# A change to a kernel

A Trainium2 kernel in raw Bass. Each change is traced through the code before it is run; then its result is given, and at the end why.

## The inputs

From the reference program:

~~~python
kernel_name = 'mk_adaln_d2_jaxref_r8_ba14d4'
~~~

The reference program's inputs, by name, type and shape:

~~~text
L0_attn_x: float32 [32, 256, 128]
L0_attn_Wq: float32 [128, 128]
L0_attn_Wk: float32 [128, 128]
L0_attn_Wv: float32 [128, 128]
L0_attn_Wo: float32 [128, 128]
L0_attn_ln_g: float32 [128]
L0_attn_ln_b: float32 [128]
L0_attn_head_scales: float32 [8]
L0_attn_head_dirs: float32 [8, 3]
L0_ffn_gate_w: bfloat16 [32, 128]
L0_ffn_bias: float32 [32]
L0_ffn_W1: bfloat16 [32, 128, 64]
L0_ffn_W3: bfloat16 [32, 128, 64]
L0_ffn_W2: bfloat16 [32, 64, 128]
L0_ffn_sw1: bfloat16 [64, 128]
L0_ffn_sw3: bfloat16 [64, 128]
L0_ffn_sw2: bfloat16 [128, 64]
L0_c: float32 [32, 128]
L0_wmod: float32 [128, 768]
L1_attn_Wk: float32 [128, 128]
L1_attn_bk: float32 [128]
L1_attn_Wq: float32 [128, 128]
L1_attn_bq: float32 [128]
L1_attn_Wv: float32 [128, 128]
L1_attn_bv: float32 [128]
L1_attn_Wbeta: float32 [16, 128]
L1_attn_bbeta: float32 [16]
L1_attn_conv_k: float32 [128, 4]
L1_attn_conv_q: float32 [128, 4]
L1_attn_conv_v: float32 [128, 4]
L1_attn_rms_w: float32 [8]
L1_attn_Wout: float32 [128, 128]
L1_attn_bout: float32 [128]
L1_ffn_norm_scale: float32 [128]
L1_ffn_w_router: float32 [8, 128]
L1_ffn_w_up: float32 [8, 704, 128]
L1_ffn_w_down: float32 [8, 128, 352]
L1_c: float32 [32, 128]
L1_wmod: float32 [128, 768]
~~~

## The kernel

This version passes the check below. Parts that the changes do not touch are left out, as marked.

~~~python
from contextlib import ExitStack
import numpy as np
import concourse.bass as bass
from concourse import mybir
F32 = mybir.dt.float32
BF16 = mybir.dt.bfloat16
U32 = mybir.dt.uint32
ALU = mybir.AluOpType
ACT = mybir.ActivationFunctionType
AX = mybir.AxisListType
B, T, D = 32, 256, 128
N = B * T
LN_EPS = 1e-5
RMS_EPS = 1e-6
CH = 512
# ... lines 16 to 26 left out
E1, HID, K1 = 8, 352, 2
# ... lines 28 to 56 left out
    at = 128 * np.arange(T // 128)[None, :] + p[:, None] + 1.0
# ... lines 58 to 75 left out
    at, out = 0, {}
# ... lines 77 to 93 left out
    def sems(self, names, tag=""):
        made = {n: self.nc.alloc_semaphore(f"{self.name}_{n}{tag}") for n in names.split()}
        self.taken += made.values()
        return Named(made)
# ... lines 98 to 160 left out
RC = CH // SLOT
class Rstd:
    STEPS = 7
# ... lines 164 to 182 left out
def load_phase(nc, dram, g):
    SIDE = PAR * TILES
    LAST = NCH // PAR - 1
    ROOT = Rstd.STEPS
    with Scope(nc, "load") as s:
        rows = s.sb("rows", [128, 4, PAR, TILES, D])
        unit = s.sb("unit", [128, PAR, TILES, D])
# ... lines 190 to 197 left out
        shift = s.sb("shift", [128, 2, 2 * SIDE])
# ... lines 199 to 207 left out
        both = range(PAR)
# ... lines 209 to 269 left out
        def _(act):
# ... lines 271 to 282 left out
            def norm2(i):
                run = i + 1
                act.wait_ge(c.shift, run + 1)
                for par in both:
# ... lines 287 to 289 left out
                    for r in range(TILES):
                        j = SIDE + par * TILES + r
                        last = nc.scalar.activation(unit2[:, par, r, :], token[par][:, 128 * r:128 * r + 128], ACT.Identity,
                                                    scale=y[:, run % 2, j:j + 1], bias=shift[:, run % 2, j:j + 1])
                    last.then_inc(k[par].unit2, 1)
            def affine(i):
                for par in both:
                    act.wait_ge(k[par].by_channel2, i + 1)
                    nc.scalar.activation(g.xnT[:, cols(i, par)], channel2[par][:, :], ACT.Identity,
                                         scale=ln[:, 0:1], bias=ln[:, 1:2]).then_inc(k[par].xn, 1)
# ... lines 300 to 308 left out
        def _(dve):
# ... lines 310 to 321 left out
            def roots(run, first, done):
                some = slice(first, 2 * SIDE)
                dve.wait_ge(c.stats, done)
                if run > 0:
                    dve.wait_ge(c.shift, run)
                for j in range(first, 2 * SIDE):
                    last = nc.vector.bn_aggr(moments[:, j, :], stats[:, j, :])
                last.then_inc(c.moments, 1)
                dve.wait_ge(c.moments, run + 1)
                nc.vector.tensor_scalar(v[:, some], moments[:, some, 1], LN_EPS, None, ALU.add).then_inc(c.v, 1)
                dve.wait_ge(c.v, run + 1)
                if run > 1:
                    for par in both:
                        dve.wait_ge(k[par].unit, min(run + 1, LAST + 1))
                        dve.wait_ge(k[par].unit2, run - 1)
                root = y[:, run % 2, some]
                nc.vector.tensor_scalar(root.bitcast(mybir.dt.int32), v[:, some].bitcast(mybir.dt.int32),
                                        -0.5, Rstd.MAGIC, ALU.mult, ALU.add).then_inc(c.guess, 1)
                dve.wait_ge(c.guess, run + 1)
                refine_roots(nc, dve, root, t[:, some], v[:, some], c.newton, ROOT * run)
                dve.wait_ge(c.newton, ROOT * (run + 1))
                nc.vector.scalar_tensor_tensor(shift[:, run % 2, some], moments[:, some, 0], -1.0, root, ALU.mult, ALU.mult)\
                    .then_inc(c.shift, 1)
# ... lines 345 to 386 left out
def attention_phase(nc, dram, g):
    with Scope(nc, "attn") as s:
# ... lines 389 to 513 left out
        def _(act):
            act.wait_ge(k.cleared, 2)
            def geo_exps(b, par, gr):
# ... lines 517 to 519 left out
                for n in range(1, KB):
                    nc.scalar.activation(p_geo[:, gr, EARLY_OFF[n]:EARLY_OFF[n + 1]],
                                         kp_wide[:, par, gr, 0:n, :].rearrange("p n i -> p (n i)"), ACT.Exp,
                                         scale=geo_cols[:, par, 0, n, gr:gr + 1], bias=geo_cols[:, par, 1, n, gr:gr + 1])
# ... lines 524 to 749 left out
class Chain:
    def __init__(self, eng, sem, per, it):
        self.eng, self.sem, self.per, self.it, self.n = eng, sem, per, it, 0
    def __call__(self, ins, wait=True):
# ... lines 754 to 758 left out
    def done(self):
        self.eng.wait_ge(self.sem, self.per * self.it + self.n)
TILES = CH // 128
ROW = D + E0
def route_phase(nc, dram, g):
    SIDE = PAR * TILES
    CHOICES = SIDE * K0
    LAST = NCH // PAR - 1
# ... lines 767 to 769 left out
    with Scope(nc, "route") as s:
        gate_w = s.sb("gate_w", [128, E0], BF16)
        gate_wf = s.sb("gate_wf", [128, E0])
        bias = s.sb("bias", [128, E0])
        iota = s.sb("iota", [128, CAP], BF16)
        before = s.sb("before", [128, 128], BF16)
# ... lines 776 to 779 left out
        unit = s.sb("unit", [128, PAR * CH])
        turned_var = s.sb("turned_var", [128, PAR * RC, SLOT])
        root_v = s.sb("root_v", [128, PAR * RC])
        root_y = s.sb("root_y", [128, PAR * RC])
        root_t = s.sb("root_t", [128, PAR * RC])
        inv = s.sb("inv", [128, PAR * CH])
        rows = s.sb("rows", [128, 2, SIDE, ROW])
# ... lines 787 to 805 left out
        mid = s.ps("mid", (128, PAR * CH))
# ... lines 807 to 813 left out
        STEPS = 2 * SIDE + 11
        MASKED = 2 * SIDE + 5
        ROOT = Rstd.STEPS
# ... lines 817 to 840 left out
        def _(pe):
# ... lines 842 to 863 left out
            def count(i):
# ... lines 865 to 901 left out
        def _(act):
# ... lines 903 to 906 left out
            def modulate(i):
                act.wait_ge(c.unit, i + 1)
                for j in range(PAR * BPC):
                    b = i * (PAR * BPC) + j
                    last = nc.scalar.activation(g.xnT[:, bass.ds(b * T, T)], unit[:, j * T:(j + 1) * T], ACT.Identity,
                                                scale=g.mod[:, 0, 4, bass.ds(b, 1)], bias=g.mod[:, 0, 3, bass.ds(b, 1)])
# ... lines 913 to 924 left out
            def weigh(i):
                at = i % 2
# ... lines 927 to 974 left out
            nc.vector.tensor_copy(before[:, :], g.t("before")).then_inc(c.consts, 1)
# ... lines 976 to 1073 left out
def experts_phase(nc, dram, g):
    LAST = E0 // PAR - 1
    AHEAD = 8
    with Scope(nc, "exp") as s:
# ... lines 1078 to 1085 left out
        rows = s.sb("rows", [128, E0 * ROW])
# ... lines 1087 to 1126 left out
        def _(pe):
# ... lines 1128 to 1134 left out
            def make_up(i):
# ... lines 1136 to 1138 left out
                for half in range(2):
                    for par in range(PAR):
                        at = (half * PAR + par) * 128
# ... lines 1142 to 1233 left out
def project_phase(nc, dram, g):
    LEAD = CONV - 1
    HEADS = H1
    SUMS = PAR * TILES * HEADS
    ROOT = Rstd.STEPS
    SIDE = PAR * TILES
    RING = 4
    with Scope(nc, "proj") as s:
# ... lines 1242 to 1244 left out
        bias = s.sb("bias", [128, 4])
        taps = s.sb("taps", [128, 3, CONV])
        last_bias = s.sb("last_bias", [128, 3])
        rows = s.sb("rows", [128, PAR, 2, TILES, D])
# ... lines 1249 to 1251 left out
        root_y = s.sb("root_y", [128, SIDE + 2 * SUMS])
        root_t = s.sb("root_t", [128, SIDE + 2 * SUMS])
        shift = s.sb("shift", [128, PAR * TILES])
        unit = s.sb("unit", [128, PAR, TILES, D])
# ... lines 1256 to 1266 left out
        sums = s.ps("sums", (128, 512))
# ... lines 1268 to 1274 left out
        LAST = NCH // PAR - 1
        cols = lambda i, par: bass.ds(i * (PAR * CH) + par * CH, CH)
        both = range(PAR)
# ... lines 1278 to 1409 left out
        def _(act):
            act.wait_ge(c.wide, 2)
            act.wait_ge(c.zeroed, 1)
            def norm(i):
                act.wait_ge(c.shift, i + 1)
                for par in both:
# ... lines 1416 to 1418 left out
                    for r in range(TILES):
                        j = par * TILES + r
                        last = nc.scalar.activation(unit[:, par, r, :], front[par][:, 128 * r:128 * r + 128], ACT.Identity,
                                                    scale=root_y[:, j:j + 1], bias=shift[:, j:j + 1])
                    last.then_inc(k[par].unit, 1)
            def modulate(i):
                for par in both:
# ... lines 1426 to 1428 left out
                    for j in range(BPC):
                        b = i * (PAR * BPC) + par * BPC + j
                        last = nc.scalar.activation(h3[:, par, j * T:(j + 1) * T], front[par][:, j * T:(j + 1) * T],
                                                    ACT.Identity, scale=g.mod[:, 1, 1, bass.ds(b, 1)],
                                                    bias=g.mod[:, 1, 0, bass.ds(b, 1)])
                    last.then_inc(k[par].modulated, 1)
            def pads(i, n):
                for par in both:
# ... lines 1437 to 1446 left out
                    nc.scalar.activation(kept[n][:, cols(i, par)], result[:, :], ACT.Identity, scale=taps[:, n, LEAD:CONV],
                                         bias=last_bias[:, n:n + 1])\
# ... lines 1449 to 1478 left out
            def tap_values(i):
                for tap in range(LEAD):
                    for par in both:
# ... lines 1482 to 1485 left out
                        nc.scalar.activation(tapped[:, use % RING], pad[:, par, 2, :, tap:tap + T], ACT.Copy,
                                             scale=taps[:, 2, tap:tap + 1]).then_inc(c.tapped, 1)
# ... lines 1488 to 1508 left out
        def _(dve):
# ... lines 1510 to 1535 left out
            def roots(run, norm, lengths):
                some = slice(0 if norm is not None else SIDE, SIDE + 2 * SUMS if lengths is not None else SIDE)
                if norm is not None:
                    dve.wait_ge(c.moments, norm + 1)
                    nc.vector.tensor_scalar(root_v[:, 0:SIDE], moments[:, :, 1], LN_EPS, None, ALU.add).then_inc(c.norm_v, 1)
                    dve.wait_ge(c.norm_v, norm + 1)
                if lengths is not None:
                    for par in both:
                        dve.wait_ge(k[par].sums0, lengths + 1)
                        dve.wait_ge(k[par].sums1, lengths + 1)
                    if lengths > 0:
                        dve.wait_ge(c.length, 3 * lengths)
                    nc.vector.tensor_scalar(root_v[:, SIDE:], sums[:, 0:2 * SUMS], 1e-30, None, ALU.max).then_inc(c.own, 1)
                    dve.wait_ge(c.own, lengths + 1)
                nc.vector.tensor_scalar(root_y[:, some].bitcast(mybir.dt.int32), root_v[:, some].bitcast(mybir.dt.int32),
                                        -0.5, Rstd.MAGIC, ALU.mult, ALU.add).then_inc(c.guess, 1)
                dve.wait_ge(c.guess, run + 1)
                refine_roots(nc, dve, root_y[:, some], root_t[:, some], root_v[:, some], c.newton, ROOT * run)
                dve.wait_ge(c.newton, ROOT * (run + 1))
                if norm is not None:
                    nc.vector.scalar_tensor_tensor(shift[:, :], moments[:, :, 0], -1.0, root_y[:, 0:SIDE], ALU.mult, ALU.mult)\
                        .then_inc(c.shift, 1)
            def convolve(i, n):
                for tap in range(LEAD):
                    for par in both:
                        done = (k[par].conv0, k[par].conv1)[n]
                        if tap == 0:
                            dve.wait_ge((k[par].padded0, k[par].padded1)[n], i + 1)
                        else:
                            dve.wait_ge(done, LEAD * i + tap)
                        out = kept[n][:, cols(i, par)].rearrange("p (b t) -> p b t", t=T)
                        nc.vector.scalar_tensor_tensor(out, pad[:, par, n, :, tap:tap + T], taps[:, n, tap:tap + 1], out,
                                                       ALU.mult, ALU.add).then_inc(done, 1)
            def invert(i):
# ... lines 1570 to 1572 left out
                nc.vector.tensor_tensor(flat, root_v[:, SIDE:], root_y[:, SIDE:], ALU.mult).then_inc(c.length, 1)
# ... lines 1574 to 1579 left out
                nc.vector.tensor_tensor(queries, queries, g.t("inv_weight_t")[:, None, :]
                                        .to_broadcast([128, HEADS * PAR * BPC, T // 128]), ALU.mult).then_inc(c.inv_made, 1)
            def scale(i, n, par):
# ... lines 1583 to 1609 left out
        def _(pool):
            def sum_rows(i):
                for par in both:
                    pool.wait_ge(k[par].rows_in, 32 * (i + 1))
                    nc.gpsimd.tensor_tensor(rows[:, par, 0], rows[:, par, 0], rows[:, par, 1], ALU.add).then_inc(k[par].summed, 1)
# ... lines 1615 to 1636 left out
            def values(i):
                for par in both:
                    pool.wait_ge(k[par].sig, i + 1)
                    v = g.vT[:, cols(i, par)]
                    nc.gpsimd.tensor_tensor(v, sig[:, par, :], v, ALU.mult).then_inc(k[par].v_part, 1)
                for par in both:
                    pool.wait_ge(k[par].v_part, i + 1)
                    pool.wait_ge(k[par].rate, i + 1)
                    v = g.vT[:, cols(i, par)]
                    nc.gpsimd.tensor_tensor(v, v, rate[:, i % 2, par, :], ALU.mult).then_inc(k[par].v_done, 1)
# ... lines 1647 to 1655 left out
def delta_phase(nc, dram, g):
# ... lines 1657 to 1661 left out
    QUAD = 4
# ... lines 1663 to 1668 left out
    with Scope(nc, "delta") as s:
        W = s.sb("W", [128, RING, DH1, B])
        sW = s.sb("sW", [128, RING, COLS])
        A = s.sb("A", [128, 8, COLS])
# ... lines 1673 to 1679 left out
        k = s.sems("zeroed product overlap cut less pairs_ready b_in v_in scaled A m3 out_made evac")
        by_half = [s.sems("m1 u m2 W", h) for h in range(2)]
# ... lines 1682 to 1707 left out
        def _(pe):
# ... lines 1709 to 1715 left out
            def values(i, pp, h):
                group = 2 * i + pp // 4
                if pp % 4 == 0 and h == 0:
                    pe.wait_ge(k.v_in, group + 1)
                moving = v_own[:, group % AHEAD, :, 2 * (pp % 4):2 * (pp % 4) + 2, some(h)].rearrange("p d t b -> p t d b")
                nc.tensor.matmul(corrections(h, pp % 2), g.t("same_head"), moving, start=True, stop=False)
# ... lines 1722 to 1753 left out
        def _(act):
            def rates(i, group):
# ... lines 1756 to 1759 left out
                nc.scalar.activation(b_ps[group % 2][:, 0:GT * B].rearrange("p (t b) -> p t b", b=B),
                                     by_token(g.bT, first, GT), ACT.Copy).then_inc(k.b_in, 1)
            def own_values(group, d):
# ... lines 1763 to 1765 left out
                ins = nc.scalar.activation(v_own[:, group % AHEAD, d], by_token(g.vT, GT * group, GT), ACT.Copy,
                                           scale=g.t("less_own")[:, d:d + 1])
                if d == DH1 - 1:
                    ins.then_inc(k.v_in, 1)
            def scale(step):
# ... lines 1771 to 1773 left out
                nc.scalar.activation(sW[:, step % RING, :], W[:, step % RING].rearrange("p d b -> p (d b)"), ACT.Copy,
                                     scale=g.t("step")[:, bass.ds(step, 1)]).then_inc(k.scaled, 1)
# ... lines 1776 to 1807 left out
        def _(dve):
# ... lines 1809 to 1832 left out
            def change(i, pp, h):
                pair = 8 * i + pp
                dve.wait_ge(by_half[h].u, pair + 1)
                key = by_token(g.kT, 2 * pair, 2)[:, :, None, some(h)].to_broadcast([128, 2, DH1, HALF])
# ... lines 1837 to 1869 left out
        def _(pool):
# ... lines 1871 to 1877 left out
            def body(i):
                for t in range(BODY):
# ... lines 1880 to 1886 left out
                    if t % QUAD == QUAD - 1:
# ... lines 1888 to 1892 left out
                        sums = A[:, first:first + QUAD].rearrange("p t (d b) -> p t d b", d=DH1)
                        query = by_token(g.qT, step - (QUAD - 1), QUAD)[:, :, None, :].to_broadcast([128, QUAD, DH1, B])
                        nc.gpsimd.tensor_tensor(m3[:, t // QUAD % 2], sums, query, ALU.mult).then_inc(k.m3, 1)
            bodies(pool, body)
def mix_phase(nc, dram, g):
    I32 = mybir.dt.int32
    HEADS = H1
    SIDE = PAR * TILES
    ROOT = Rstd.STEPS
    RMS, NORM, HEAD = slice(0, SIDE), slice(SIDE, 2 * SIDE), slice(2 * SIDE, 2 * SIDE + SIDE * HEADS)
    ROUTE = 17
    MASKED = 14
# ... lines 1905 to 1910 stand in the diff
        per_channel = s.sb("per_channel", [128, 3])
        sq = s.sb("sq", [128, 2, PAR, CH])
# ... lines 1913 to 1915 left out
        root_y = s.sb("root_y", [128, 2, HEAD.stop])
        root_t = s.sb("root_t", [128, HEAD.stop])
        shift = s.sb("shift", [128, 2, SIDE])
# ... lines 1919 to 1921 left out
        mixed = s.sb("mixed", [128, PAR, CH])
        unit = s.sb("unit", [128, PAR, TILES, D])
        h4 = s.sb("h4", [128, PAR, CH])
        rows = s.sb("rows", [128, 2, PAR, TILES, K1, ROW1])
        ids = s.sb("ids", [128, N // 128, K1], U32)
        slot = s.sb("slot", [128, N // 128 * K1], U32)
# ... lines 1928 to 1937 left out
        before = s.sb("before", [128, 128], BF16)
# ... lines 1939 to 1941 left out
        best = s.sb("best", [128, SIDE, K1])
# ... lines 1943 to 1945 left out
        onehot = s.sb("onehot", [128, SIDE, K1, E1])
        mask = s.sb("mask", [128, SIDE + 1, E1], BF16)
        less = s.sb("less", [128, SIDE, E1 + K1])
        ex = s.sb("ex", [128, SIDE, E1 + K1])
        total = s.sb("total", [128, SIDE])
        place = s.sb("place", [128, SIDE, E1])
        own = s.sb("own", [128, SIDE, K1, E1])
        place_of = s.sb("place_of", [128, SIDE, K1])
        base = s.sb("base", [128, E1])
        mid = [s.ps(f"mid{par}") for par in range(PAR)]
        front = [s.ps(f"front{par}") for par in range(PAR)]
# ... lines 1957 to 1973 stand in the diff
                sp.dma_start(dst, dram[name]).then_inc(c.w_in, 16)
            sp.dma_start(g.keptT[:, 0:PAR * CH], g.x_kept[:, 0:PAR * CH]).then_inc(c.x_first, 16)
# ... lines 1976 to 1989 left out
        def _(pe):
            pe.wait_ge(c.w_ready, 2)
            pe.wait_ge(c.consts, 5)
# ... lines 1993 to 2000 stand in the diff
                        first = par * TILES + r
                        last = nc.tensor.matmul(head_sums[:, first:first + 128 - SIDE + 1:SIDE], sq[:, 0, par, 128 * r:128 * r + 128],
                                                g.t("same_head")[:, 0:128:DH1], start=True, stop=True)
                last.then_inc(c.heads, 1)
            def narrow(i):
# ... lines 2006 to 2011 stand in the diff
                for par in both:
                    if i > 0:
                        pe.wait_ge(k[par].mixed, i)
                    for r in range(TILES):
                        last = nc.tensor.matmul(mid[par][:, 128 * r:128 * r + 128], pick[:, par * TILES + r, :], inv_t[:, :],
                                                start=True, stop=True)
                    last.then_inc(k[par].wide, 1)
            def project_out(i, par):
                pe.wait_ge(k[par].on, i + 1)
                nc.tensor.matmul(mid[par][:, :], w_out[:, :], on[:, par, :], start=True, stop=True).then_inc(k[par].out_made, 1)
# ... lines 2022 to 2030 left out
            def channels(i, par):
                pe.wait_ge(k[par].unit, i + 1)
                for r in range(TILES):
                    last = nc.tensor.transpose(front[par][:, 128 * r:128 * r + 128], unit[:, par, r, :], g.t("ident"))
                last.then_inc(k[par].by_channel, 1)
            def router_and_rows(i):
                if i > 0:
                    pe.wait_ge(c.counted, i)
                for par in both:
                    pe.wait_ge(k[par].modulated, i + 1)
                    if i > 0:
                        pe.wait_ge(k[par].rows_read, i)
# ... lines 2043 to 2048 left out
            def sum_rows(i):
                if i > 0:
                    pe.wait_ge(c.sums_read, i)
                for par in both:
                    pe.wait_ge(k[par].sq2, i + 1)
                    for r in range(TILES):
                        j = par * TILES + r
                        last = nc.tensor.matmul(row_sums[:, j:j + 1], sq[:, 1, par, 128 * r:128 * r + 128],
                                                g.t("ones")[:, 0:1], start=True, stop=True)
                last.then_inc(c.row_sums, 1)
            def count(i):
# ... lines 2060 to 2065 left out
                nc.tensor.matmul(counts, before[:, :], flat, start=True, stop=False)
                for d in range(1, SIDE + 1):
                    last = nc.tensor.matmul(counts[:, d * E1:WIDTH], ones[:, :], flat[:, 0:WIDTH - d * E1],
# ... lines 2069 to 2089 stand in the diff
                    back(b + 1)
                if 0 <= b <= LAST:
                    sum_rows(b)
# ... lines 2093 to 2099 stand in the diff
                for par in both:
                    nc.scalar.activation(sq[:, 0, par, :], g.vT[:, cols(i, par)], ACT.Square).then_inc(k[par].sq0, 1)
            def narrow(i):
# ... lines 2103 to 2106 left out
                nc.scalar.activation(inv_t[:, :], narrow_ps, ACT.Copy).then_inc(c.narrow_out, 1)
            def norm(i):
                act.wait_ge(c.shift, i + 1)
                for par in both:
                    act.wait_ge(k[par].by_token, i + 1)
                    if i > 0:
                        act.wait_ge(k[par].by_channel, i)
# ... lines 2114 to 2121 stand in the diff
                if i > 0:
                    act.wait_ge(k[par].x_added, i)
                nc.scalar.activation(mixed[:, par, :], mid[par][:, :], ACT.Identity, bias=per_channel[:, 1:2])\
                    .then_inc(k[par].mixed, 1)
            def modulate(i, par):
# ... lines 2127 to 2130 left out
                for j in range(BPC):
                    b = i * (PAR * BPC) + par * BPC + j
                    last = nc.scalar.activation(h4[:, par, j * T:(j + 1) * T], front[par][:, j * T:(j + 1) * T],
                                                ACT.Identity, scale=g.mod[:, 1, 4, bass.ds(b, 1)],
                                                bias=g.mod[:, 1, 3, bass.ds(b, 1)])
                last.then_inc(k[par].modulated, 1)
            def square(i):
                if i > 0:
                    act.wait_ge(c.row_sums, i)
                for par in both:
                    act.wait_ge(k[par].modulated, i + 1)
# ... lines 2142 to 2157 stand in the diff
                nc.scalar.activation(ex[:, :, :], less[:, :, :], ACT.Exp).then_inc(c.exp, 1)
            def scale_up(n):
                if n == 0:
                    act.wait_ge(c.up_in, 16)
                some = g.w_up[:, n * (2 * E1 // PIECES):(n + 1) * (2 * E1 // PIECES), :]
# ... lines 2163 to 2168 stand in the diff
                if 0 <= b <= LAST:
                    norm(b)
# ... lines 2171 to 2179 left out
                if b >= 1:
                    copy_rows(b - 1, 1)
# ... lines 2182 to 2189 stand in the diff
            nc.vector.tensor_scalar(w_out[:, :], w_out[:, :], per_channel[:, 0:1], None, ALU.mult).then_inc(c.w_ready, 1)
            nc.vector.tensor_scalar(router[:, :], router[:, :], per_channel[:, 2:3], None, ALU.mult).then_inc(c.w_ready, 1)
            nc.vector.tensor_copy(before[:, :], g.t("before")).then_inc(c.consts, 1)
# ... lines 2193 to 2198 left out
            def roots(run, heads, norm, rms):
                some = slice(RMS.start if rms is not None else NORM.start if norm is not None else HEAD.start,
                             HEAD.stop if heads is not None else NORM.stop if norm is not None else RMS.stop)
                now = run % 2
                if run > 0:
                    dve.wait_ge(c.newton, ROOT * run)
                if rms is not None:
                    dve.wait_ge(c.row_sums, rms + 1)
                    nc.vector.tensor_scalar(root_v[:, RMS], row_sums, 1.0 / D, RMS_EPS, ALU.mult, ALU.add).then_inc(c.sums_read, 1)
                    dve.wait_ge(c.sums_read, rms + 1)
                if norm is not None:
                    dve.wait_ge(c.moments, norm + 1)
                    nc.vector.tensor_scalar(root_v[:, NORM], moments[:, :, 1], LN_EPS, None, ALU.add).then_inc(c.norm_v, 1)
                    dve.wait_ge(c.norm_v, norm + 1)
                if heads is not None:
                    dve.wait_ge(c.heads, heads + 1)
                    nc.vector.tensor_scalar(root_v[:, HEAD], head_sums, 1.0 / DH1, RMS_EPS, ALU.mult, ALU.add)\
                        .then_inc(c.heads_read, 1)
                    dve.wait_ge(c.heads_read, heads + 1)
# ... lines 2218 to 2227 stand in the diff
                dve.wait_ge(c.guess, run + 1)
                refine_roots(nc, dve, y, root_t[:, some], root_v[:, some], c.newton, ROOT * run)
                dve.wait_ge(c.newton, ROOT * (run + 1))
                if norm is not None:
                    nc.vector.scalar_tensor_tensor(shift[:, now, :], moments[:, :, 0], -1.0, root_y[:, now, NORM], ALU.mult, ALU.mult)\
                        .then_inc(c.shift, 1)
            def scale_heads(i):
                for par in both:
                    dve.wait_ge(k[par].wide, i + 1)
                    if i > 0:
                        dve.wait_ge(k[par].out_made, i)
                    nc.vector.tensor_tensor(on[:, par, :], mid[par][:, :], g.vT[:, cols(i, par)], ALU.mult).then_inc(k[par].on, 1)
            def add_mixed(i):
                dve.wait_ge(c.x_first if i == 0 else c.x_rest, 16)
                for par in both:
                    dve.wait_ge(k[par].mixed, i + 1)
                    for j in range(BPC):
                        b = i * (PAR * BPC) + par * BPC + j
                        x = g.keptT[:, bass.ds(b * T, T)]
                        last = nc.vector.scalar_tensor_tensor(x, mixed[:, par, j * T:(j + 1) * T],
                                                              g.mod[:, 1, 2, bass.ds(b, 1)], x, ALU.mult, ALU.add)
                    last.then_inc(k[par].x_added, 1)
# ... lines 2250 to 2269 left out
            def choose(i):
                then = Chain(dve, c.route, ROUTE, i)
# ... lines 2272 to 2278 stand in the diff
                    then(nc.vector.tensor_tensor(tied[:, :, :], scores[:, :, :], best[:, :, n:n + 1].to_broadcast([128, SIDE, E1]),
                                                 ALU.is_equal))
                    then(nc.vector.tensor_tensor(tied[:, :, :], tied[:, :, :], from_end[:, None, :].to_broadcast([128, SIDE, E1]),
                                                 ALU.mult))
                    if n == 0:
                        if i > 0:
                            dve.wait_ge(c.exp, i)
                        then(nc.vector.tensor_tensor(less[:, :, 0:E1], scores[:, :, :], best[:, :, 0:1].to_broadcast([128, SIDE, E1]),
                                                     ALU.subtract), wait=False)
                    then(nc.vector.tensor_reduce(first[:, :], tied[:, :, :], AX.X, ALU.max))
                    then(nc.vector.tensor_tensor(onehot[:, :, n, :], tied[:, :, :], first[:, :, None].to_broadcast([128, SIDE, E1]),
# ... lines 2290 to 2293 left out
                then(nc.vector.tensor_tensor(less[:, :, E1:E1 + K1], best[:, :, :], best[:, :, 0:1].to_broadcast([128, SIDE, K1]),
# ... lines 2295 to 2297 left out
                with nc.allow_low_precision(reason="sums of one-hot rows are 0 or 1"):
                    then(nc.vector.tensor_tensor(mask[:, 0:SIDE, :], onehot[:, :, 0, :], onehot[:, :, 1, :], ALU.add), wait=False)
                return then
            def rank(i):
# ... lines 2302 to 2304 left out
                nc.vector.tensor_tensor(place[:, :, :], counts[:, 0:SIDE * E1].rearrange("p (j e) -> p j e", e=E1),
                                        base[:, None, :].to_broadcast([128, SIDE, E1]), ALU.add).then_inc(c.placed, 1)
                dve.wait_ge(c.placed, i + 1)
                nc.vector.tensor_tensor(base[:, :], base[:, :], counts[:, SIDE * E1:(SIDE + 1) * E1], ALU.add).then_inc(c.counted, 1)
                nc.vector.tensor_tensor(own[:, :, :, :], onehot[:, :, :, :], place[:, :, None, :].to_broadcast([128, SIDE, K1, E1]),
# ... lines 2310 to 2314 left out
            def share(i, then):
# ... lines 2316 to 2318 left out
                then(nc.vector.tensor_tensor(g.gate1[:, tiles(i), :], ex[:, :, E1:E1 + K1], total[:, :, None].to_broadcast([128, SIDE, K1]),
                                             ALU.mult))
            def tile_table():
# ... lines 2322 to 2330 left out
                table(nc.vector.tensor_tensor(past[:, :, :], g.t("iota")[:, :, None].to_broadcast([128, TILES1, E1]),
                                              ends[:, None, :].to_broadcast([128, TILES1, E1]), ALU.is_ge))
                table(nc.vector.tensor_reduce(of_tile[:, :], past[:, :, :], AX.X, ALU.add))
                table(nc.vector.tensor_scalar(g.tile_expert[:, :], of_tile[:, :], E1 - 1.0, None, ALU.min), wait=False)
# ... lines 2335 to 2351 stand in the diff
                    statistics(b + 1)
                if 0 <= b <= LAST:
                    skip(b)
        @block.gpsimd
        def _(pool):
# ... lines 2357 to 2360 left out
            nc.gpsimd.memset(rows[:, :, :, :, :, D + 1:ROW1].rearrange("p a b j n w -> p (a b j n) w"), 0.0).then_inc(c.ids_made, 1)
# ... lines 2362 to 2364 left out
                .then_inc(c.ids_made, 1)
            pool.wait_ge(c.filled, 1)
            pool.wait_ge(c.ids_made, 3)
            nc.gpsimd.tensor_scalar(fill[:, :, D:D + 1].bitcast(U32), fill_id[:, :, None], float(K1 * N), None, ALU.add)\
                .then_inc(c.filled, 1)
# ... lines 2370 to 2377 stand in the diff
                nc.gpsimd.tensor_copy(slot[:, first * K1:(first + SIDE) * K1], place_of[:, :, :].rearrange("p j c -> p (j c)"))\
                    .then_inc(c.slots, 1)
                pool.wait_ge(c.named, i + 1)
                pool.wait_ge(c.slots, i + 1)
                for par in both:
                    pool.wait_ge(k[par].rows_read, i + 1)
# ... lines 2384 to 2398 stand in the diff
    AHEAD = 2
    BEHIND = 2
    WIDE = P * 128
    with Scope(nc, "ffn") as s:
# ... lines 2403 to 2409 left out
        ring = [s.sems("loaded sent", n) for n in range(RING)]
        padded = s.sems("padded").padded
        k = [s.sems("w_val w_gate turned x_copied gate val sg hid down y", par) for par in range(2)]
        block = s.block()
        @block.sync
        def _(sp):
            for n in range(TILES1):
                row = nc.sync.value_load(g.tile_row[0:1, n:n + 1], min_val=0, max_val=E1 * CAP1 + (E1 - 1) * 128)
                if n >= RING:
                    sp.wait_ge(ring[n % RING].sent, 16 * (n // RING))
                sp.dma_start(xg[:, n % RING, :], g.rows1[bass.ds(row, 128), :]).then_inc(ring[n % RING].loaded, 16)
        @block.gpsimd
        def _(pool):
            for n in range(TILES1):
                pool.wait_ge(k[n % 2].y, n // 2 + 1)
                nc.gpsimd.indirect_dma_start(g.choice_rows, bass.IndirectOffsetOnAxis(xg[:, n % RING, D:D + 1].bitcast(U32), 0),
                                             y[:, n % RING, :], None).then_inc(ring[n % RING].sent, 16)
            for u in range(RING):
                pool.wait_ge(ring[u].sent, 16 * ((TILES1 - 1 - u) // RING + 1))
# ... lines 2429 to 2470 left out
        def _(act):
            def copy_x(n):
# ... lines 2473 to 2476 left out
                nc.scalar.activation(xgT[:, n % 4, :], x_ps[par][:, 0:128], ACT.Copy).then_inc(k[par].x_copied, 1)
            def bring_gate(n):
# ... lines 2479 to 2481 left out
                nc.scalar.activation(w_up[:, n % 4, 1, 0:HID], g.w_up[:, bass.ds(e * 2 + 1, 1), :].rearrange("c o h -> c (o h)"),
                                     ACT.Copy).then_inc(k[n % 2].w_gate, 1)
# ... lines 2484 to 2498 left out
        def _(dve):
# ... lines 2500 to 2514 left out
            def output(n):
                par = n % 2
                dve.wait_ge(k[par].down, n // 2 + 1)
                if n >= RING:
                    dve.wait_ge(ring[n % RING].sent, 16 * (n // RING))
# ... lines 2520 to 2529 left out
def combine_phase(nc, dram, g, out):
    with Scope(nc, "comb") as s:
        rows = s.sb("rows", [128, PAR, K1, TILES, D])
        part = s.sb("part", [128, PAR, K1, TILES, D])
        mixed = s.sb("mixed", [128, PAR, TILES, D])
        y = s.sb("y", [128, PAR, CH])
        done = s.sb("done", [128, PAR, TILES, D])
        by_channel = [s.ps(f"by_channel{par}") for par in range(PAR)]
        by_row = [s.ps(f"by_row{par}") for par in range(PAR)]
        k = [s.sems("in0 in1 part0 part1 mixed turned y back copied out", par) for par in range(PAR)]
# ... lines 2540 to 2542 left out
        both = range(PAR)
        by_tile = lambda ap: ap.rearrange("(r p) c -> p r c", p=128)
        @block.sync
        def _(sp):
            for i in range(0, NCH // PAR):
                for par in both:
                    sp.wait_ge(k[par].part0, i)
                    sp.wait_ge(k[par].part1, i)
                    for c, sem in enumerate((k[par].in0, k[par].in1)):
                        sp.dma_start(rows[:, par, c], by_tile(g.choice_rows[cols(i, par, c * N), :])).then_inc(sem, 16)
        @block.tensor
        def _(pe):
            for i in range(0, NCH // PAR):
                for par in both:
                    pe.wait_ge(k[par].mixed, i + 1)
# ... lines 2558 to 2569 left out
        def _(act):
            for i in range(0, NCH // PAR):
# ... lines 2572 to 2576 left out
                for par in both:
                    act.wait_ge(k[par].copied, i + 1)
                    act.dma_start(by_tile(out_rows[cols(i, par), :]), done[:, par]).then_inc(k[par].out, 16)
# ... lines 2580 to 2582 left out
        def _(dve):
            for i in range(0, NCH // PAR):
# ... lines 2585 to 2590 left out
                for par in both:
# ... lines 2592 to 2594 left out
                    nc.vector.tensor_tensor(mixed[:, par], part[:, par, 0], part[:, par, 1], ALU.add).then_inc(k[par].mixed, 1)
# ... lines 2596 to 2648 left out
def build(nc, dram, out):
# ... lines 2650 to 2652 left out
    with ExitStack() as ctx:
# ... lines 2654 to 2661 left out
        g.mod = ctx.enter_context(nc.sbuf_tensor("mod", [128, 2, 6, B], F32))
# ... lines 2663 to 2665 left out
        g.rows = nc.dram_tensor("rows", (N + CAP, ROW), F32, kind="Internal").ap()
# ... lines 2667 to 2702 left out
~~~

## The check

Each version is built for the chip and then run in the instruction-level simulator with its race detector on. The run must end, and the outputs must be finite and agree with the reference within bounds. A version can fail by a data race, a semaphore race, a deadlock, NaN or inf, wrong values, a read of memory that it has not written, or a refusal by the build. The simulator fills memory that was never written with NaN and refuses most reads of bytes that still belong to an earlier tile.

## Change 1, to the kernel above

~~~diff
--- before.py
+++ after.py
@@ -1905,6 +1905,7 @@
     FAR = -3.0e38
     LAST = NCH // PAR - 1
     PIECES = 4
+    FLIGHT = 3
     with Scope(nc, "mix") as s:
         w_out = s.sb("w_out", [128, D])
         router = s.sb("router", [128, E1])
@@ -1957,17 +1958,19 @@
         rowt = [s.ps(f"rowt{par}") for par in range(PAR)]
         small = s.ps("small")
         sums = s.ps("sums")
-        head_sums, narrow_ps, row_sums = sums[:, 0:128], sums[:, 128:256], sums[:, 256:256 + SIDE]
+        head_sums, narrow_ps, row_sums = sums[:, 0:128], mid[0][:, 0:128], sums[:, 256:256 + SIDE]
         logits, counts = small[:, 0:SIDE * E1], small[:, SIDE * E1:(2 * SIDE + 1) * E1]
         c = s.sems("w_in w_ready x_first x_rest up_in up_scaled down_in consts picks region filled spare_in fills_in table ids_made"
                    " heads heads_read row_sums sums_read norm_v guess newton shift stats moments narrow narrow_out"
                    " logits scored route mask placed counted owned ranked exp named slots")
         k = [s.sems("sq0 wide on out_made mixed x_added by_token unit by_channel modulated sq2 turned rows_read skipped",
                     par) for par in range(PAR)]
-        sent = list(s.sems("sent_even sent_odd").values())
+        sent = list(s.sems("sent0 sent1 sent2").values())
         block = s.block()
         cols = lambda i, par: bass.ds(i * (PAR * CH) + par * CH, CH)
         both = range(PAR)
+        def sent_by(count, n):
+            return (count - n + FLIGHT - 1) // FLIGHT
         @block.sync
         def _(sp):
             for dst, name in ((w_out[:, :], "w1_out"), (router[:, :], "router"), (per_channel[:, :], "cols1")):
@@ -1993,8 +1996,8 @@
             def sum_heads(i):
                 if i > 0:
                     pe.wait_ge(c.heads_read, i)
-                if i > 2:
-                    pe.wait_ge(c.sums_read, i - 2)
+                if i > 3:
+                    pe.wait_ge(c.sums_read, i - 3)
                 for par in both:
                     pe.wait_ge(k[par].sq0, i + 1)
                     for r in range(TILES):
@@ -2006,6 +2009,7 @@
                 pe.wait_ge(c.newton, ROOT * (i + 1))
                 if i > 0:
                     pe.wait_ge(c.narrow_out, i)
+                    pe.wait_ge(k[0].mixed, i)
                 nc.tensor.transpose(narrow_ps, root_y[:, i % 2, HEAD], g.t("ident")).then_inc(c.narrow, 1)
             def widen(i):
                 pe.wait_ge(c.narrow_out, i + 1)
@@ -2069,21 +2073,20 @@
                                             start=False, stop=d == SIDE)
                 last.then_inc(c.mask, 1)
             sum_heads(0)
+            sum_heads(1)
             for b in range(-1, LAST + 2):
                 if b + 1 <= LAST:
                     if b == -1:
                         pe.wait_ge(c.picks, SIDE)
                     narrow(b + 1)
                     widen(b + 1)
-                if b == -1:
-                    sum_heads(1)
                 for par in both:
                     if b + 1 <= LAST:
                         project_out(b + 1, par)
                     if 0 <= b <= LAST:
                         channels(b, par)
-                if b >= 0 and b + 2 <= LAST:
-                    sum_heads(b + 2)
+                if b + 3 <= LAST:
+                    sum_heads(b + 3)
                 if b >= 1:
                     count(b - 1)
                 if b + 1 <= LAST:
@@ -2093,7 +2096,6 @@
                     router_and_rows(b)
         @block.scalar
         def _(act):
-            act.wait_ge(c.w_in, 48)
             def head_squares(i):
                 if i > 0:
                     act.wait_ge(c.heads, i)
@@ -2114,8 +2116,8 @@
                     for r in range(TILES):
                         j = par * TILES + r
                         last = nc.scalar.activation(unit[:, par, r, :], front[par][:, 128 * r:128 * r + 128], ACT.Identity,
-                                                    scale=root_y[:, (i + 1) % 2, SIDE + j:SIDE + j + 1],
-                                                    bias=shift[:, (i + 1) % 2, j:j + 1])
+                                                    scale=root_y[:, i % 2, SIDE + j:SIDE + j + 1],
+                                                    bias=shift[:, i % 2, j:j + 1])
                     last.then_inc(k[par].unit, 1)
             def add_bias(i, par):
                 act.wait_ge(k[par].out_made, i + 1)
@@ -2142,16 +2144,16 @@
                     nc.scalar.activation(sq[:, 1, par, :], h4[:, par, :], ACT.Square).then_inc(k[par].sq2, 1)
             def copy_rows(i, par):
                 if par == 0:
-                    act.wait_ge(c.newton, ROOT * (i + 3))
+                    act.wait_ge(c.newton, ROOT * (i + 4))
                 act.wait_ge(k[par].turned, i + 1)
                 if i > 1:
-                    for done in sent:
-                        act.wait_ge(done, 16 * SIDE * K1 // 2 * (i - 1))
+                    for n, done in enumerate(sent):
+                        act.wait_ge(done, 16 * sent_by((i - 1) * SIDE * K1, n))
                 for r in range(TILES):
                     j = par * TILES + r
                     last = nc.scalar.activation(rows[:, i % 2, par, r, :, 0:D],
                                                 rowt[par][:, None, 128 * r:128 * r + 128].to_broadcast([128, K1, D]),
-                                                ACT.Copy, scale=root_y[:, i % 2, j:j + 1])
+                                                ACT.Copy, scale=root_y[:, (i + 1) % 2, j:j + 1])
                 last.then_inc(k[par].rows_read, 1)
             def exps(i):
                 act.wait_ge(c.route, ROUTE * i + MASKED)
@@ -2163,6 +2165,8 @@
                 nc.scalar.activation(some, some, ACT.Copy, scale=per_channel[:, 2:3]).then_inc(c.up_scaled, 1)
             head_squares(0)
             head_squares(1)
+            head_squares(2)
+            act.wait_ge(c.w_in, 48)
             for b in range(-1, LAST + 2):
                 if b + 1 <= LAST:
                     narrow(b + 1)
@@ -2182,8 +2186,8 @@
                     exps(b - 1)
                 if 0 <= b < PIECES:
                     scale_up(b)
-                if b + 3 <= LAST:
-                    head_squares(b + 3)
+                if b + 4 <= LAST:
+                    head_squares(b + 4)
         @block.vector
         def _(dve):
             dve.wait_ge(c.w_in, 48)
@@ -2218,10 +2222,10 @@
                 if run > 1:
                     dve.wait_ge(c.narrow, min(run - 1, LAST + 1))
                     for par in both:
-                        if run > 2:
-                            dve.wait_ge(k[par].unit, min(run - 2, LAST + 1))
                         if run > 3:
-                            dve.wait_ge(k[par].rows_read, run - 3)
+                            dve.wait_ge(k[par].unit, min(run - 3, LAST + 1))
+                        if run > 4:
+                            dve.wait_ge(k[par].rows_read, run - 4)
                 y = root_y[:, now, some]
                 nc.vector.tensor_scalar(y.bitcast(I32), root_v[:, some].bitcast(I32), -0.5, Rstd.MAGIC, ALU.mult, ALU.add)\
                     .then_inc(c.guess, 1)
@@ -2272,7 +2276,7 @@
                 for par in both:
                     dve.wait_ge(k[par].turned, i + 1)
                 nc.vector.tensor_tensor(score[:, :, :], logits.rearrange("p (j e) -> p j e", e=E1),
-                                        root_y[:, i % 2, RMS][:, :, None].to_broadcast([128, SIDE, E1]), ALU.mult).then_inc(c.scored, 1)
+                                        root_y[:, (i + 1) % 2, RMS][:, :, None].to_broadcast([128, SIDE, E1]), ALU.mult).then_inc(c.scored, 1)
                 dve.wait_ge(c.scored, i + 1)
                 def first_best(scores, n):
                     then(nc.vector.tensor_reduce(best[:, :, n], scores[:, :, :], AX.X, ALU.max))
@@ -2335,17 +2339,23 @@
                 table(nc.vector.tensor_tensor(past[:, :, :], past[:, :, :], jump[:, None, :].to_broadcast([128, TILES1, E1]), ALU.mult))
                 table(nc.vector.tensor_reduce(first_row[:, :], past[:, :, :], AX.X, ALU.add))
                 table(nc.vector.scalar_tensor_tensor(g.tile_row[:, :], g.t("iota"), 128.0, first_row[:, :], ALU.mult, ALU.add))
+            def round_of_roots(b):
+                roots(b + 2, b + 2 if b + 2 <= LAST else None, b if 0 <= b <= LAST else None, b - 1 if b >= 1 else None)
+            round_of_roots(-2)
             for b in range(-1, LAST + 2):
-                roots(b + 1, b + 1 if b + 1 <= LAST else None, b if 0 <= b <= LAST else None, b - 1 if b >= 1 else None)
+                if b >= 0:
+                    round_of_roots(b)
+                if b + 1 <= LAST:
+                    scale_heads(b + 1)
+                if b == -1:
+                    round_of_roots(b)
                 then = choose(b - 1) if b >= 1 else None
                 if b + 1 <= LAST:
-                    scale_heads(b + 1)
+                    add_mixed(b + 1)
                 if b >= 1:
                     rank(b - 1)
                 if b == LAST + 1:
                     tile_table()
-                if b + 1 <= LAST:
-                    add_mixed(b + 1)
                 if b >= 1:
                     share(b - 1, then)
                 if b + 1 <= LAST:
@@ -2370,8 +2380,8 @@
             def send(i):
                 first = i * SIDE
                 if i > 1:
-                    for done in sent:
-                        pool.wait_ge(done, 16 * SIDE * K1 // 2 * (i - 1))
+                    for n, done in enumerate(sent):
+                        pool.wait_ge(done, 16 * sent_by((i - 1) * SIDE * K1, n))
                 nc.gpsimd.tensor_copy(rows[:, i % 2, :, :, :, D:D + 1].bitcast(U32).rearrange("p a j n w -> p (a j n) w"),
                                       ids[:, first:first + SIDE, :].rearrange("p t c -> p (t c)")[:, :, None]).then_inc(c.named, 1)
                 pool.wait_ge(c.ranked, i + 1)
@@ -2384,15 +2394,15 @@
                     for j in range(TILES):
                         for n in range(K1):
                             at = (first + par * TILES + j) * K1 + n
-                            if at > 1:
-                                pool.wait_ge(sent[at % 2], 16 * (at // 2))
+                            if at >= FLIGHT:
+                                pool.wait_ge(sent[at % FLIGHT], 16 * (at // FLIGHT))
                             nc.gpsimd.indirect_dma_start(g.rows1, bass.IndirectOffsetOnAxis(slot[:, at:at + 1], 0),
-                                                         rows[:, i % 2, par, j, n, :], None).then_inc(sent[at % 2], 16)
+                                                         rows[:, i % 2, par, j, n, :], None).then_inc(sent[at % FLIGHT], 16)
             for i in range(0, LAST + 1):
                 send(i)
             pool.wait_ge(c.up_scaled, PIECES)
-            for done in sent:
-                pool.wait_ge(done, 16 * SIDE * K1 // 2 * (LAST + 1))
+            for n, done in enumerate(sent):
+                pool.wait_ge(done, 16 * sent_by((LAST + 1) * SIDE * K1, n))
 def ffn_phase(nc, dram, g):
     P = len(HC)
     RING = 16
~~~

### Trace

1. Hunks, in order.
- `FLIGHT = 3` added.
- `narrow_ps` moves from the `sums` bank to `mid[0][:, 0:128]`; three `sent` semaphores replace two; `sent_by` added.
- `sum_heads`: wait on `c.sums_read` goes from `i - 2` to `i - 3`.
- `narrow` (PE): gains `pe.wait_ge(k[0].mixed, i)`.
- PE loop: `sum_heads(1)` before the loop, then `sum_heads(b + 3)`.
- ACT: the `c.w_in` wait moves behind `head_squares(0..2)`; `norm` uses parity `i % 2`; `copy_rows` waits `ROOT * (i + 4)` and uses parity `(i + 1) % 2`; `head_squares(b + 4)`.
- DVE `roots`: the reuse waits shift by one; `choose` uses parity `(i + 1) % 2`.
- DVE loop: run `b + 2`, with heads `b + 2`; `scale_heads` and `add_mixed` move earlier.
- Pool: `sent` indexed by `at % FLIGHT`, with the drains through `sent_by`.

2. Sizes. N = 8192 and CH = 512 give 16 chunks. The root layout and BPC use are consistent with PAR = 2: TILES = 4, SIDE = 8, LAST = 7. K1 = 2, so 16 sends per iteration. HEAD is 128 wide, since its transpose fills `[:, 0:128]`.

3. `sent_by(count, n)` should count the `at < count` with `at % 3 == n`. For count 16: n=0 gives 18//3 = 6 (0,3,..,15), n=1 gives 17//3 = 5 (1..13), n=2 gives 16//3 = 5 (2..14). The sum is 16. For 128: 43, 43, 42, sum 128. For i = 2 both `send` and `copy_rows` wait for the counts of 16, which is `send(0)`, the previous user of `rows[:, 0]`. Right.

4. Can two DMAs share a semaphore in flight? At `at = 3` Pool waits `sent[0] >= 16`, at 4 `sent[1] >= 16`, at 17 `sent[2] >= 16 * 5` (2,5,8,11,14). Every earlier DMA on that semaphore has finished. The Trainium skill's DMA page warns that two DMAs in flight on one semaphore can satisfy a wait early; here each slot has its own. The final waits drain all 128.

5. Parities. Run r writes `root_y[:, r % 2]`. Heads i is run i: `narrow` reads `i % 2` after `ROOT * (i + 1)`. Norm i has b = i, run i+2: parity `i % 2`, as ACT now reads; `shift[:, now]` has the same parity. Rms i has b = i+1, run i+3: parity `(i + 1) % 2`, as `copy_rows` and `choose` read; completion is newton `ROOT * (i + 4)`. For i = 7 that is run 10, the last (b = 8), newton 77. All agree.

6. Reuse of a `root_y` half by run r, previously used by run r-2. Heads r-2: needs `c.narrow >= r - 1`, present. Norm of run r-2 is r-4: needs `unit >= r - 3`, present for r > 3. Rms is r-5: needs `rows_read >= r - 4`, present for r > 4. Run 4 writes half 0 after run 2, whose norm 0 needs unit 1; the wait is min(1, 8) = 1. Run 10: rms 5 of run 8 needs rows_read 6; the wait is 6. The `unit` wait also covers `shift`. DVE's own read in `choose` finishes at `c.scored`.

7. Slices. Runs 0 and 1: heads only, `some` = HEAD. Run 2: NORM to HEAD, both written. Runs 3 to 7: all. Runs 8 and 9: RMS and NORM. Run 10: RMS only. No unwritten `root_v` column enters.

8. `narrow_ps` in `mid[0]`. The last use of that bank before `narrow(i)` is `project_out(i-1, 0)`, read by ACT in `add_bias` with `.then_inc(k[par].mixed, 1)`. The new wait `k[0].mixed >= i` covers exactly that, and transitively DVE's earlier `scale_heads` read through `on` and `out_made`. ACT then reads `narrow_ps`; `widen` waits `c.narrow_out, i + 1` before writing `mid[0]`. The transpose is fp32 [128,128], and every later writer has `start=True`, so the bank's has_written bits carry nothing over. No collision with `mid[0]` remains.

9. The `sums` bank now has PE writes of heads and rows against DVE reads of both. Can PE `sum_heads(b + 3)` meet DVE reading row sums? It waits `heads_read >= b + 3`, given in round(b) after the row read of rms b-1; the next row sum, `sum_rows(b)`, is issued later on PE. For i = 4 (b = 1) the explicit wait is `sums_read >= 1`, met in round(1). Closed.

10. Can `sum_rows(b)` meet DVE reading `head_sums` in round(b)? Its `sums_read >= b` alone is met before the heads read. At b = 5 no `sum_heads` precedes it to supply a heads_read wait, so this is the open trip. But it also waits `sq2 >= 6`, from `square(5)`, which waits `modulated`; that result is computed from `front`, which `channels(5)` writes after `unit`, and `norm(5)` waits `c.shift >= 6`. That increment is at the end of round(5), after heads_read 8. Conversely, heads b+3 is read in round(b+1) only behind `c.row_sums >= b + 1`. Ordered both ways.

11. Deadlock at the start. ACT `head_squares(0)`; PE `sum_heads(0)`; ACT `head_squares(1)` on heads 1; DVE round(-2) raises heads_read 1; PE `sum_heads(1)`; ACT `head_squares(2)` on heads 2; PE `narrow(0)` on newton 7; ACT `narrow(0)`; PE `widen(0)`; DVE `scale_heads(0)`; PE `project_out(0)`, then `sum_heads(2)` wanting heads_read 2. DVE round(-1) supplies it, wanting only heads 2. ACT `head_squares(3)` wants heads 3, supplied. The DVE setup and the producer of `picks` are partly left out, but ACT's first loop action already depended on the first round, so they cannot need ACT's loop.

12. Middle trip b = 3. DVE round(3), run 5: heads 6 from `sum_heads(5)` in PE trip 2; row_sums 3 from `sum_rows(2)`; moments 4 from `statistics(3)` in trip 2; narrow 4 from trip 2; unit 2; rows_read 1. All are earlier. `scale_heads(4)` needs PE `widen(4)`, which needs newton 35, run 4, done in trip 2, and mixed 4. PE then reaches `sum_heads(6)` on heads_read 6, given in round(3), and sums_read 3, also given there.

13. `add_mixed(4)` now precedes `rank(2)`. It waits for ACT `add_bias(4)`. Part of ACT's order is left out, but everything in that trip, such as `norm(3)`, `copy_rows(2)` (newton 42, round(3)) and `exps(2)` (on `choose(2)`), is satisfied by DVE work before `add_mixed`. PE `count(2)` waits on the mask from `choose(2)`, before `rank(2)`. `then` spans `add_mixed`, which does not touch `c.route`, so its counts hold.

14. The last trips. b = 6: no heads; `c.narrow` wait min(7, 8) = 7. b = 7: 8, from `narrow(7)` in trip 6. b = 8: rms 7 from `sum_rows(7)` in trip 7; `copy_rows(7)` follows. No wait names an increment that never comes.

15. The moved `c.w_in` wait. `head_squares` reads only `g.vT` and writes `sq[:, 0]`; `per_channel` is first used in `add_bias` and `scale_up`, inside the loop behind the wait. `sq[:, 0]` reuse is guarded by `act.wait_ge(c.heads, i)`. Closed.

16. Weighing: parities, counts, bank order and start-up all close. The riskiest new access is the transpose into `mid[0]`, closed by `pe.wait_ge(k[0].mixed, i)` before it and `pe.wait_ge(c.narrow_out, i + 1)` after. The left-out lines that might use an old run number are the residual risk. The forecast is a pass.

Verdict before the run: it passes the check (chance of passing: 88 in 100).

### Result

The version passed the check. It also gave the right result on a Trainium2 chip.

## Why change 1 passed

A near version failed with a data race:

~~~text
PsumBankConflict: PSUM bank conflict (core 0): DVE READ(mix_sums) and the earlier PE WRITE(mix_sums) both use PSUM bank 7, partitions 0-31, and nothing orders them: the earlier instruction is PE instruction #4138 and engine DVE is only synchronized with PE instructions through #4137.
Prior Instruction I-22125 :  PE Matmult wait:S[mix_narrow_out]>=1 out=[dt.float32@mix_sums_set+128:[[512, 128], [1, 128]]] in=[dt.float32@tables_sb_set:[[2944, 128], [1, 128]], dt.float32@mix_root_y_set+160:[[288, 128], [1, 128]]] start_tensor_calc=True stop_tensor_calc=True is_transpose=True tile_size=(128, 128) tile_position=(0, 0)  update:S[mix_narrow]++1
[cut]
~~~

From that version to this one:

~~~diff
--- before.py
+++ after.py
@@ -1959,5 +1959,5 @@
         small = s.ps("small")
         sums = s.ps("sums")
-        head_sums, narrow_ps, row_sums = sums[:, 0:128], sums[:, 128:256], sums[:, 256:256 + SIDE]
+        head_sums, narrow_ps, row_sums = sums[:, 0:128], mid[0][:, 0:128], sums[:, 256:256 + SIDE]
         logits, counts = small[:, 0:SIDE * E1], small[:, SIDE * E1:(2 * SIDE + 1) * E1]
         c = s.sems("w_in w_ready x_first x_rest up_in up_scaled down_in consts picks region filled spare_in fills_in table ids_made"
@@ -1970,4 +1970,6 @@
         cols = lambda i, par: bass.ds(i * (PAR * CH) + par * CH, CH)
         both = range(PAR)
+        def sent_by(count, n):
+            return (count - n + FLIGHT - 1) // FLIGHT
         @block.sync
         def _(sp):
@@ -2008,4 +2010,5 @@
                 if i > 0:
                     pe.wait_ge(c.narrow_out, i)
+                    pe.wait_ge(k[0].mixed, i)
                 nc.tensor.transpose(narrow_ps, root_y[:, i % 2, HEAD], g.t("ident")).then_inc(c.narrow, 1)
             def widen(i):
@@ -2145,6 +2148,6 @@
                 act.wait_ge(k[par].turned, i + 1)
                 if i > 1:
-                    for done in sent:
-                        act.wait_ge(done, 16 * SIDE * K1 // 2 * (i - 1))
+                    for n, done in enumerate(sent):
+                        act.wait_ge(done, 16 * sent_by((i - 1) * SIDE * K1, n))
                 for r in range(TILES):
                     j = par * TILES + r
@@ -2375,6 +2378,4 @@
             nc.gpsimd.tensor_scalar(fill[:, :, D:D + 1].bitcast(U32), fill_id[:, :, None], float(K1 * N), None, ALU.add)\
                 .then_inc(c.filled, 1)
-            def sent_by(count, n):
-                return (count - n + FLIGHT - 1) // FLIGHT
             def send(i):
                 first = i * SIDE
~~~

The place most exposed is the PSUM bank `sums`. In both kernels run `i` reads heads `i`, and `narrow(i)` waits for that run's `newton`, so the transpose comes after that read. Before the change the next read, in run `i + 1`, stood behind `scale_heads(i)`, whose wait on `wide` put it after the transpose. The change takes heads one round earlier: from run 2 on, run `i + 1` stands ahead of `scale_heads(i)`. `narrow(1)` waits for newton 14 (runs 0 and 1), while DVE in run 2 may be reading `head_sums` for heads 2.

The near version still had `narrow_ps` in `sums[:, 128:256]`. Its message names a transpose to `mix_sums_set+128` waiting on `mix_narrow_out>=1`, with `root_y` at +160 = 144 + 16. That is `narrow(1)`. The DVE read is not printed; it is likely run 2's read of `head_sums`. The columns differ, but the bank is one. The message decides by bank and partitions, and the Trainium skill's PSUM page says the same: guard by bank × quadrant.

Here `narrow_ps` is `mid[0][:, 0:128]`. `pe.wait_ge(k[0].mixed, i)` puts the transpose after ACT's read of `project_out(i-1, 0)`, and `pe.wait_ge(c.narrow_out, i + 1)` keeps `widen` off until ACT has copied it. The new place without the `mixed` wait is not run. `sums` then holds only heads and row sums, ordered by `heads_read`, `sums_read` and the `shift` to `sq2` chain.

The trace in hindsight. The forecast was right. Step 8 decided it, with steps 9 and 10 for what stays in `sums`. Recounted: 43 + 43 + 42 = 128 sends, run 10 ends at newton 77, and `narrow(7)` gives the 8 that run 9 waits for. Step 2's sizes rest on a left-out PAR; the message's `root_y` row of 288 = 2 × 144 fits them. Steps 11 and 13 rest partly on left-out lines (the producer of `picks`, part of ACT's trip order); the simulator pass settles those doubts about hanging there, and the chip run also gave the right result. The trace did not say why `narrow_ps` had to leave `sums`, which the near version shows.

To carry over. When a round of reads is moved earlier in a pipeline, list every other engine's access to the same PSUM bank, reads and disjoint columns included, and check that a wait orders each one before or after the read that now runs ahead. If an output moves to another bank, check its wait against that bank's last reader.
